# A change to a kernel

A Trainium2 kernel in Tile for eight cores. Each change is traced through the code before it is run; then its result is given, and at the end why.

## The inputs

From the reference program:

~~~python
kernel_name = 'mk_hybrid_d1_jaxref_r8_8b538b'
~~~

The reference program's inputs, by name, type and shape, before any split over the cores:

~~~text
L0_attn_a_x: bfloat16 [2, 1024, 128]
L0_attn_a_Wq: bfloat16 [128, 128]
L0_attn_a_Wk: bfloat16 [128, 128]
L0_attn_a_Wv: bfloat16 [128, 128]
L0_attn_a_Wo: bfloat16 [128, 128]
L0_attn_a_bo: bfloat16 [128]
L0_attn_b_Wq: bfloat16 [128, 128]
L0_attn_b_bq: bfloat16 [128]
L0_attn_b_Wk: bfloat16 [128, 128]
L0_attn_b_bk: bfloat16 [128]
L0_attn_b_Wv: bfloat16 [128, 128]
L0_attn_b_bv: bfloat16 [128]
L0_attn_b_Wo: bfloat16 [128, 128]
L0_attn_b_bo: bfloat16 [128]
L0_attn_b_gamma: bfloat16 [128]
L0_attn_b_beta: bfloat16 [128]
L0_ffn_router_w: bfloat16 [128, 8]
L0_ffn_router_b: bfloat16 [8]
L0_ffn_w1: bfloat16 [8, 128, 1024]
L0_ffn_w2: bfloat16 [8, 512, 128]
~~~

## The kernel

This version passes the check below. Parts that the changes do not touch are left out, as marked.

~~~python
import numpy as np
import concourse.bass as bass
from concourse import mybir
BF = mybir.dt.bfloat16
F32 = mybir.dt.float32
ACT = mybir.ActivationFunctionType
ALU = mybir.AluOpType
AX = mybir.AxisListType
ENG = mybir.EngineType
GROUPS = [list(range(8))]
P = 128
LNEXP = "natural_log_exp_and_others"
ISQ = float(1.0 / np.sqrt(8.0))
SHIFT = 1.15
C_ID, C_CAUSAL, C_SUB, C_C8, C_C448, C_E64, C_THR, C_TH3, C_IND, C_SEL, C_N = 0, 128, 256, 260, 268, 276, 284, 308, 332, 348, 364
def input_shard_spec():
    return {"L0_attn_a_x": ("core_a", None, None)}
def _const_table():
    k = np.arange(P)
    t = np.zeros((P, C_N), np.float32)
    t[:, C_ID:C_ID + 128] = np.eye(P)
    t[:, C_CAUSAL:C_CAUSAL + 128] = k[:, None] <= k[None, :]
    for s in range(4):
        t[:96, C_SUB + s] = (k[:96] % 32) // 8 == s
        t[96 + s, C_SUB + s] = 1.0
    e = np.arange(8)
    t[:, C_C8:C_C8 + 8] = 8 - e
    t[:, C_C448:C_C448 + 8] = 448 - 64 * e
    t[:, C_E64:C_E64 + 8] = 64 * e
    t[:, C_THR:C_THR + 24] = np.tile(64.0 * np.arange(1, 4), 8)
    t[:, C_TH3:C_TH3 + 24] = np.repeat(np.arange(3), 8)
    t[:, C_IND:C_IND + 16] = k[:, None] // 8 == np.arange(16)[None, :]
    for g in range(4):
        for s in range(4):
            t[4 * g + s, C_SEL + 4 * g + s] = -1.0
    return t
def _core_table():
    t = np.zeros((4, P, 3), np.float32)
    c = np.arange(P) // 32
    for j in range(4):
        t[j, :, 0] = c < j
        t[j, :, 1] = -(c >= j).astype(np.float32)
        t[j, :, 2] = -256.0 * (4 - j) + 1e-5
    return t.reshape(4 * P, 3)
def kernel(tc, ins, outs):
    with tc.manual_schedule(engines={ENG.PE, ENG.Activation, ENG.DVE, ENG.Pool, ENG.SP}):
        _kernel(tc, ins, outs)
def _kernel(tc, ins, outs):
# ... lines 49 to 51 left out
    V, S, T, G = nc.vector, nc.scalar, nc.tensor, nc.gpsimd
    D = nc.sync
    const_d = nc.inline_tensor(_const_table())
    core_d = nc.inline_tensor(_core_table())
    with tc.sbuf_pool(name="w", bufs=1) as w, tc.sbuf_pool(name="act", bufs=1) as a, tc.sbuf_pool(name="rot", bufs=4) as rot:
        pid = D.partition_id()
        jj = D.snap(pid & 3)
        x_sb = w.tile([P, 8, P], BF, name="x_sb")
        D.dma_start(out=x_sb[:], in_=x[0].rearrange("(p b) c -> p b c", b=8))
        xo_sb = w.tile([P, 2, P], BF, name="xo_sb")
        D.dma_start(out=xo_sb[:], in_=x[0, bass.ds(jj * 256, 256), :].rearrange("(b p) c -> p b c", p=P))
        wa = w.tile([P, 4, P], BF, name="wa")
        cst = w.tile([P, C_N], F32, name="cst")
        S.dma_start(out=cst[:], in_=const_d[:, :])
# ... lines 66 to 68 left out
        ct = w.tile([P, 3], F32, name="ct")
        D.dma_start(out=ct[:], in_=core_d[bass.ds(jj * 128, 128), :])
        xr_sb = w.tile([P, 2, P], BF, name="xr_sb")
        D.dma_start(out=xr_sb[:], in_=x[0, bass.ds(jj * 256, 256), :].rearrange("(p b) c -> p b c", b=2))
        def bcast_row(name, key, n):
            t = w.tile([P, n], BF, name=name)
            D.dma_start(out=t[:], in_=ins[key][:].rearrange("(o n) -> o n", o=1).broadcast_to([P, n]))
            return t
        bo_a = bcast_row("bo_a", "L0_attn_a_bo", P)
        rw = w.tile([P, 8], BF, name="rw")
        D.dma_start(out=rw[:], in_=ins["L0_ffn_router_w"][:, :])
        rb = bcast_row("rb", "L0_ffn_router_b", 8)
        w1 = w.tile([P, 8, 1024], BF, name="w1")
        w2 = w.tile([P, 8, 4, P], BF, name="w2")
# ... lines 83 to 85 left out
        wb = w.tile([P, 4, P], BF, name="wb")
        for i, n in enumerate(("Wq", "Wk", "Wv", "Wo")):
            D.dma_start(out=wb[:, i, :], in_=ins["L0_attn_b_" + n][:, :])
        bq1 = w.tile([1, P], BF, name="bq1")
        D.dma_start(out=bq1[:], in_=ins["L0_attn_b_bq"][:].rearrange("(o n) -> o n", o=1))
        bv = w.tile([P, 1], BF, name="bv")
# ... lines 92 to 97 left out
        sub = cst[:, C_SUB:C_SUB + 4]
        c8 = cst[:, C_C8:C_C8 + 8]
        c448 = cst[:, C_C448:C_C448 + 8]
        thr = cst[:, C_THR:C_THR + 24]
        th3 = cst[:, C_TH3:C_TH3 + 24]
        warm = w.tile([P, 512], BF, name="warm")
        V.memset(warm[:], 0.0)
        eps = w.tile([P, 1], F32, name="eps")
        V.memset(eps[:], 1e-5)
        ones32 = w.tile([P, P], F32, name="ones32")
        V.memset(ones32[:], 1.0)
        at = a.tile([P, 2, 256], F32, name="at")
        V.memset(at[:, 1, 0:128], 0.0)
        xm = a.tile([P, 8, 129], F32, name="xm")
        V.memset(xm[:, :, 128:129], 1.0)
        ones_b = w.tile([P, 256], BF, name="ones_b")
        G.memset(ones_b[:], 1.0)
        ones24 = w.tile([P, 24], F32, name="ones24")
        G.memset(ones24[:], 1.0)
        scan = [a.tile([P, 25], F32, name="scan%d" % i) for i in range(2)]
        for i in range(2):
            G.memset(scan[i][:, 0:1], 0.0)
        kst = w.tile([P, 4, 1024], BF, name="kst")
        vst = w.tile([P, 8, 16, 17], BF, name="vst")
        slot_id = w.tile([P, 704], mybir.dt.float16, name="slot_id")
        G.iota(slot_id[:], pattern=[[1, 704]], base=0, channel_multiplier=0, allow_small_or_imprecise_dtypes=True)
        G.memset(kst[96:100, :, :], 1.0)
        G.memset(vst[:, :, :, 16:17], 1.0)
        def warm_pe(ps, n):
            for _ in range(n):
                T.matmul(ps, warm[:, 0:128], warm[:, 0:ps.shape[-1]], start=True, stop=True)
        def rstd(var, tag, nb, scale=1.0):
            lnv = a.tile([P, nb], F32, name="lnv_" + tag)
            r = a.tile([P, nb], F32, name="r_" + tag)
            S.activation(lnv[:], var, ACT.Ln, bias=eps[:], scale=scale)
            S.activation(r[:], lnv[:], ACT.Exp, scale=-0.5)
            return r
        def stats2(srcs, tag):
            st = a.tile([P, 2, 6], F32, name="st_" + tag)
            mv = a.tile([P, 2, 2], F32, name="mv_" + tag)
            for b in range(2):
                V.bn_stats(st[:, b, :], srcs[b])
                V.bn_aggr(mv[:, b, :], st[:, b, :])
            return mv
        def ln_apply(dst, src, mv, r, b):
            V.tensor_scalar(dst, src, mv[:, b, 0:1], r[:, b:b + 1], ALU.subtract, ALU.mult)
        with tc.psum_pool(name="psA", bufs=1) as pa:
            wps = pa.tile([P, 512], F32, name="wps")
            warm_pe(wps[:], 8)
            ident_b = w.tile([P, P], BF, name="ident_b")
            V.tensor_copy(ident_b[:], ident)
            ab_ps = pa.tile([P, 2, P], F32, name="ab_ps", tag="ab_ps")
            ab = w.tile([P, 2, P], F32, name="ab")
            T.matmul(ab_ps[:, 0, :], wa[:, 0, :], wa[:, 1, :], start=True, stop=True)
            S.activation(ab[:, 0, :], ab_ps[:, 0, :], ACT.Copy, scale=0.01)
            warm_pe(wps[:], 4)
            mvo = stats2([xo_sb[:, 0, :], xo_sb[:, 1, :]], "o")
            ro = rstd(mvo[:, :, 1], "o", 2)
            st8 = a.tile([P, 8, 6], F32, name="st8")
            for b in range(8):
                V.bn_stats(st8[:, b, :], x_sb[:, b, :])
                if b == 2:
                    xon = a.tile([P, 2, P], F32, name="xon")
                    for q in range(2):
                        ln_apply(xon[:, q, :], xo_sb[:, q, :], mvo, ro, q)
            xoT_ps = pa.tile([P, 256], F32, name="xoT_ps")
            for b in range(2):
                T.transpose(xoT_ps[:, b * P:(b + 1) * P], xon[:, b, :], ident)
            xoT = a.tile([P, 256], F32, name="xoT")
            S.copy(xoT[:], xoT_ps[:])
            mean = a.tile([P, 8], F32, name="mean8")
            dm = a.tile([P, 8], F32, name="dm8")
            var = a.tile([P, 8], F32, name="var8")
# ... lines 171 to 177 left out
            g_ps = pa.tile([P, 256], F32, name="g_ps")
            T.matmul(g_ps[:], ab[:, 0, :], xoT[:], start=True, stop=True)
            gT = a.tile([P, 256], F32, name="gT")
            S.copy(gT[:], g_ps[:])
            wr = a.tile([P, 8], F32, name="wr8")
            V.tensor_scalar(wr[:], r8[:], ct[:, 0:1], None, ALU.mult)
            wn = a.tile([P, 8], F32, name="wn8")
# ... lines 185 to 190 left out
            ur = a.tile([P, 8], F32, name="ur8")
            un = a.tile([P, 8], F32, name="un8")
            uh = a.tile([P, 2, 8], BF, name="uh8")
            uns = a.tile([P, 1], F32, name="uns")
# ... lines 195 to 198 left out
            at_ps = pa.tile([P, 2, 256], F32, name="at_ps")
            m_ps = pa.tile([P, 129], F32, name="m_ps")
# ... lines 201 to 208 left out
            s_ps = pa.tile([P, 1], F32, name="s_ps")
# ... lines 210 to 213 left out
            d_ps = pa.tile([P, 2], F32, name="d_ps", tag="wps")
            m_sb = a.tile([P, 129], F32, name="m_sb")
            S.copy(m_sb[:], m_ps[:])
            s_sb = a.tile([P, 1], F32, name="s_sb")
            V.tensor_copy(s_sb[:], s_ps[:])
            tp = pa.tile([P, P], BF, name="woT_ps", tag="s_ps")
            T.transpose(tp[:], wa[:, 3, :], ident_b[:])
            woT = w.tile([P, P], BF, name="woT")
            V.tensor_copy(woT[:], tp[:])
            n_ps = pa.tile([P, 256], F32, name="n_ps")
# ... lines 224 to 228 left out
            xob = a.tile([P, 2, P], F32, name="xob")
            for b in range(2):
                G.tensor_tensor(xob[:, b, :], xr_sb[:, b, :], bo_a[:], ALU.add)
            numT = a.tile([P, 256], F32, name="numT")
# ... lines 233 to 237 left out
            den = a.tile([P, 2], F32, name="den")
            V.tensor_scalar(den[:], d_ps[:], ct[:, 2:3], None, ALU.add)
            rden = a.tile([P, 2], F32, name="rden")
            V.reciprocal(rden[:], den[:])
            y_ps = [pa.tile([P, P], F32, name="y_ps%d" % b, tag=("ab_ps", "s_ps")[b]) for b in range(2)]
            x1 = a.tile([P, 2, P], F32, name="x1")
# ... lines 244 to 247 left out
        ind_b = w.tile([P, 16], BF, name="ind_b")
        wqk = w.tile([P, 2, 4, 3, 32], BF, name="wqk")
        rw32 = w.tile([P, 8], F32, name="rw32")
        upper_b = w.tile([P, P], BF, name="upper_b")
        e64_b = w.tile([1, 8], BF, name="e64_b")
        wo32 = w.tile([P, P], F32, name="wo32")
        sel_b = w.tile([16, 16], BF, name="sel_b")
        sub_b = w.tile([P, 4], BF, name="sub_b")
        wk2 = w.tile([P, P], F32, name="wk2")
        wkh = w.tile([P, 16], F32, name="wkh")
        bqr = w.tile([1, 4, 3, 32], BF, name="bqr")
        fb = {}
        def early_consts():
            G.tensor_copy(rw32[:], rw[:])
            G.tensor_tensor(upper_b[:], causal, ident, ALU.subtract)
            G.tensor_copy(e64_b[:], cst[0:1, C_E64:C_E64 + 8])
        def late_consts():
            for k in range(3):
                G.tensor_copy(wqk[:, 0, :, k, :], wb[:, 0, :].rearrange("p (g i) -> p g i", g=4))
                G.tensor_copy(wqk[:, 1, :, k, :], wb[:, 1, :].rearrange("p (g i) -> p g i", g=4))
                G.tensor_copy(bqr[:, :, k, :], bq1[:].rearrange("p (g i) -> p g i", g=4))
            G.tensor_copy(wo32[:], wb[:, 3, :])
            G.tensor_copy(sel_b[:], cst[0:16, C_SEL:C_SEL + 16])
            G.tensor_copy(sub_b[:], sub)
            G.tensor_tensor(wk2[:], wb[:, 1, :], wb[:, 1, :], ALU.mult)
        def ffn(xin, tag, hl, res, mid=None):
            nk = 2 if hl else 1
            sc = scan[0 if hl else 1]
            with tc.psum_pool(name="psF" + tag, bufs=1, reuse_waits="tile") as pf, tc.psum_pool(name="psG" + tag, bufs=2, reuse_waits="tile") as pg:
                yA_ps = pf.tile([P, 4, P], F32, name="yA_ps", tag="b2")
                t_ps = pf.tile([P, 2, P], F32, name="t_ps", tag="b0")
                lg_ps = pf.tile([P, 2, 8], F32, name="lg_ps", tag="b1")
                rt_ps = pf.tile([P, 5, 8], F32, name="rt_ps", tag="b3")
                tT = a.tile([P, 2, P], F32, name="tT_" + tag)
                st = a.tile([P, 2, 6], F32, name="st_" + tag)
                mv = a.tile([P, 2, 2], F32, name="mv_" + tag)
# ... lines 284 to 289 left out
                for b in range(2):
# ... lines 291 to 293 left out
                lg = a.tile([P, 2, 8], F32, name="lg_" + tag)
                lt = a.tile([P, 2, 8], F32, name="lt_" + tag)
                mx = a.tile([P, 2], F32, name="mx_" + tag)
                key = a.tile([P, 2, 8], F32, name="key_" + tag)
                km = a.tile([P, 2], F32, name="km_" + tag)
                oh = a.tile([P, 2, 8], BF, name="oh_" + tag)
                nmr = a.tile([P, 2], F32, name="nmr_" + tag)
                V.scalar_tensor_tensor(nmr[:], mv[:, :, 0], -1.0, r[:], ALU.mult, ALU.mult)
                xnf = a.tile([P, 2, P], F32, name="xnf_" + tag)
                xh = a.tile([P, nk, 2, P], BF, name="xh_" + tag)
# ... lines 304 to 319 left out
                nmx = a.tile([P, 2], F32, name="nmx_" + tag)
                ex = a.tile([P, 2, 8], F32, name="ex_" + tag)
                prob = a.tile([P, 2], F32, name="prob_" + tag)
# ... lines 323 to 326 left out
                warm_pe(yA_ps[:].rearrange("p a b -> p (a b)"), 6)
                one = ones_b[:, 0:128]
                T.matmul(rt_ps[:, 0, :], one, oh[:, 0, :], start=True, stop=False)
                T.matmul(rt_ps[:, 0, :], one, oh[:, 1, :], start=False, stop=True)
                T.matmul(rt_ps[:, 1, :], upper_b[:], oh[:, 0, :], start=True, stop=True)
# ... lines 332 to 336 left out
                T.matmul(rt_ps[:, 4, :], upper_b[:], oh[:, 1, :], start=False, stop=False)
                T.matmul(rt_ps[:, 4, :], one[0:1, :], e64_b[:], start=False, stop=True)
                warm_pe(yA_ps[:].rearrange("p a b -> p (a b)"), 8)
                ov = a.tile([P, 8, 3], F32, name="ov_" + tag)
                dd = a.tile([P, 8], F32, name="dd_" + tag)
                sl = a.tile([P, 2, 8], F32, name="sl_" + tag)
                slot = a.tile([P, 2], F32, name="slot_" + tag)
# ... lines 344 to 350 left out
                disp = a.tile([P, 2, 704], BF, name="disp_" + tag)
                for b in range(2):
                    V.tensor_scalar(disp[:, b, :], slot_id[:], slot[:, b:b + 1], None, ALU.is_equal)
                oc = a.tile([1, 3, 8], F32, name="oc_" + tag)
                oe = a.tile([1, 3], F32, name="oe_" + tag)
                oi = a.tile([1, 3], mybir.dt.int32, name="oi_" + tag)
                V.tensor_tensor(oc[:], sc[0:1, 3:25:3].unsqueeze(1).broadcast_to([1, 3, 8]), th3[0:1].rearrange("p (a b) -> p a b", a=3), ALU.is_le)
                V.tensor_reduce(oe[:], oc[:], AX.X, ALU.add)
                V.tensor_scalar(oi[:], oe[:], 7.0, None, ALU.min)
                V.reciprocal(prob[:], prob[:])
                xs = a.tile([P, nk, 704], BF, name="xs_" + tag)
                xa_ps = [pf.tile([P, 512], F32, name="xa_ps%d" % k, tag="b%d" % (4 + k)) for k in range(nk)]
                xb_ps = pf.tile([P, nk, 192], F32, name="xb_ps", tag="b3")
# ... lines 364 to 369 left out
                if hl:
# ... lines 371 to 377 left out
                dA_ps = pf.tile([P, 4, 2, P], BF, name="dA_ps", tag="b0")
                dB_ps = pf.tile([64, 3, 2, P], BF, name="dB_ps", tag="b1")
                dT = a.tile([P, 7, 2, P], BF, name="dT_" + tag)
                def make_dT():
                    for b in range(2):
                        for c in range(4):
                            T.transpose(dA_ps[:, c, b, :], disp[:, b, c * P:(c + 1) * P], ident_b[:])
                        for c in range(3):
                            T.transpose(dB_ps[:, c, b, :], disp[:, b, 512 + c * 64:512 + (c + 1) * 64], ident_b[:])
                yB_ps = pf.tile([64, 3, P], F32, name="yB_ps", tag="b3")
                regs = {}
                u_of = {}
                def up_mm(j):
                    h_ps = pg.tile([P, 8, 64], F32, name="h_ps")
                    xsl = xs[:, :, j * 64:(j + 1) * 64]
                    for ch in range(8):
                        if j < 8:
                            wt = w1[:, j, ch * P:(ch + 1) * P]
                        else:
                            wt = w1[:, bass.ds(regs[j], 1), ch * P:(ch + 1) * P].rearrange("p a b -> p (a b)")
                        for k in range(nk):
                            T.matmul(h_ps[:, ch, :], wt, xsl[:, k, :], start=(k == 0), stop=(k == nk - 1))
                    return h_ps
                def up_act(j, h_ps):
                    si = rot.tile([P, 256], F32, name="si")
                    S.activation(si[:], h_ps[:, 0:4, :].rearrange("p a b -> p (a b)"), ACT.Silu)
                    u = rot.tile([P, nk, 256], BF, name="u%d" % nk)
                    gg = h_ps[:, 4:8, :].rearrange("p a b -> p (a b)")
                    if hl:
                        u32 = rot.tile([P, 256], F32, name="u32")
                        V.tensor_tensor(u32[:], si[:], gg, ALU.mult)
                        S.copy(u[:, 0, :], u32[:])
                        V.tensor_tensor(u[:, 1, :], u32[:], u[:, 0, :], ALU.subtract)
                    else:
                        V.tensor_tensor(u[:, 0, :], si[:], gg, ALU.mult)
                    u_of[j] = u
                def down(js):
                    for ch in range(4):
                        for k in range(nk):
                            for j in js:
                                if j < 8:
                                    o = yA_ps[64 * (j % 2):64 * (j % 2) + 64, j // 2, :]
                                    wt = w2[:, j, ch, :]
                                else:
                                    o = yB_ps[:, j - 8, :]
                                    wt = w2[:, bass.ds(regs[j], 1), ch, :].rearrange("p a b -> p (a b)")
                                T.matmul(o, u_of[j][:, k, ch * 64:(ch + 1) * 64], wt, start=(ch == 0 and k == 0), stop=(ch == 3 and k == nk - 1))
                ys = a.tile([P, nk, 7, P], BF, name="ys_" + tag)
                def evac(sl_rows, c0, c1, src):
                    S.copy(ys[0:sl_rows, 0, c0:c1, :], src)
                    if hl:
                        V.tensor_tensor(ys[0:sl_rows, 1, c0:c1, :], src, ys[0:sl_rows, 0, c0:c1, :], ALU.subtract)
                o_ps = [pf.tile([P, P], F32, name="o_ps%d" % b, tag="b%d" % (4 + b)) for b in range(2)]
                def combine(c, first, last):
                    rows = P if c < 4 else 64
                    for b in range(2):
                        for k in range(nk):
                            T.matmul(o_ps[b][:], dT[0:rows, c, b, :], ys[0:rows, k, c, :], start=(first and k == 0), stop=(last and k == nk - 1))
                hs = {}
                for step in ("u0", "u1", "a0", "t", "u2", "a1", "u3", "a2", "x", "d0", "u4", "a3", "e0", "u5", "a4", "d2", "u6", "a5", "e2", "u7", "a6",
                             "d4", "r", "u8", "a7", "e4", "u9", "a8", "d6", "u10", "a9", "e6", "d8", "c0", "c2", "a10", "d9", "c4", "c6", "d10"):
                    kind = step[0]
                    j = int(step[1:]) if len(step) > 1 else 0
                    if kind == "u":
                        hs[j] = up_mm(j)
                    elif kind == "a":
                        up_act(j, hs[j])
                        if j == 10:
                            S.preload_act_table_set(LNEXP)
                    elif kind == "t":
                        make_dT()
                    elif kind == "x":
                        V.tensor_copy(dT[:, 0:4, :, :], dA_ps[:])
                        S.copy(dT[0:64, 4:7, :, :], dB_ps[:])
                    elif kind == "d":
                        down((j, j + 1) if j < 8 else (j,))
                    elif kind == "r":
                        for q in range(8, 11):
                            regs[q] = T.value_load(oi[0:1, q - 8:q - 7], min_val=0, max_val=7)
                    elif kind == "e":
                        evac(P, j // 2, j // 2 + 1, yA_ps[:, j // 2:j // 2 + 1, :])
                    elif kind == "c":
                        combine(j // 2, j == 0, False)
                if mid is not None:
                    mid()
                evac(64, 4, 7, yB_ps[:])
                for c in range(4, 7):
                    combine(c, False, c == 6)
# ... lines 466 to 468 left out
        x2 = a.tile([P, 2, P], F32, name="x2")
        ffn([x1[:, b, :] for b in range(2)], "1", True, [x2[:, b, :] for b in range(2)], mid=late_consts)
        pidv = V.partition_id()
        av = V.snap(pidv & 4)
        ag_all = a.tile([P, 8, 512], BF, name="ag_all")
        qst = w.tile([P, 4, 4, 256], BF, name="qst")
        xb = a.tile([P, 4, 512], BF, name="xb")
        xn3 = a.tile([P, 2, P], F32, name="xn3")
        xT3 = a.tile([P, 2, 256], BF, name="xT3")
        ctxn = a.tile([P, 2, P], F32, name="ctxn")
        rz = a.tile([P, 2, 16], F32, name="rz")
        with tc.psum_pool(name="psC", bufs=1) as psc, tc.psum_pool(name="psK", bufs=1) as pk, tc.sbuf_pool(name="pt", bufs=12) as ppt:
            c_ps = [psc.tile([P, 16, 17], F32, name="c_ps%d" % qb) for qb in range(2)]
            with tc.psum_pool(name="psQ", bufs=1) as pq:
                mv = stats2([x2[:, 0, :], x2[:, 1, :]], "B")
                r = rstd(mv[:, :, 1], "B", 2)
                t_ps = pq.tile([P, 256], F32, name="t_ps")
                for b in range(2):
                    ln_apply(xn3[:, b, :], x2[:, b, :], mv, r, b)
                    T.transpose(t_ps[:, b * P:(b + 1) * P], xn3[:, b, :], ident)
                S.copy(xT3[:, 0, :], t_ps[:])
                V.tensor_tensor(xT3[:, 1, :], t_ps[:], xT3[:, 0, :], ALU.subtract)
                V.tensor_reduce(wkh[:], wk2[:].rearrange("p (h d) -> p h d", h=16), AX.X, ALU.add)
                n_ps = pq.tile([P, 256], F32, name="nq_ps")
                T.matmul(n_ps[:, 0:16], ones32[:], wkh[:], start=True, stop=True)
                V.scalar_tensor_tensor(ind_b[:], n_ps[:, 0:16], SHIFT * SHIFT, cst[:, C_IND:C_IND + 16], ALU.mult, ALU.mult)
                q_ps = pq.tile([P, 4, 256], F32, name="q_ps")
# ... lines 496 to 502 left out
                qsq = a.tile([P, 256], BF, name="qsq")
# ... lines 504 to 510 left out
                lnc = a.tile([16, 256], F32, name="lnc")
                cc_b = a.tile([16, 256], BF, name="cc_b")
                S.activation(lnc[:], n_ps[0:16, :], ACT.Ln, bias=eps[0:16, :])
                S.activation(cc_b[:], lnc[:], ACT.Exp, scale=0.5)
                qrep = a.tile([P, 4, 256], BF, name="qrep")
                for g in range(4):
                    T.matmul(q_ps[96:100, g, :], sel_b[:, 4 * g:4 * g + 4], cc_b[:], start=True, stop=True, tile_position=(0, 96))
                for g in range(4):
                    S.copy(qrep[0:100, g, :], q_ps[0:100, g, :])
                    V.tensor_tensor(qrep[32:64, g, :], q_ps[32:64, g, :], qrep[32:64, g, :], ALU.subtract)
                    if g == 0:
                        for s in range(4):
                            V.tensor_scalar(qst[0:100, g, s, :], qrep[0:100, g, :], sub[0:100, s:s + 1], None, ALU.mult)
            with tc.psum_pool(name="psS", bufs=2) as pss:
                for i in range(4):
                    V.tensor_copy(xb[:, i, :], ag_all[:, bass.ds(av + i, 1), :].rearrange("p a b -> p (a b)"))
                k_tiles = {}
                def k_mm(g):
                    k_ps = pk.tile([P, 2, 512], F32, name="k_ps")
                    for i in range(2):
                        for k in range(2):
                            T.matmul(k_ps[0:96, i, :], wqk[:, 1, g, :, :].rearrange("p a b -> p (a b)"), xb[:, 2 * i:2 * i + 2, k * 256:(k + 1) * 256],
                                     start=(k == 0), stop=(k == 1))
                    k_tiles[g] = k_ps
                def k_evac(g, i, eng):
                    k_ps = k_tiles[g]
                    kk = kst[:, g, i * 512:(i + 1) * 512]
                    if eng == "S":
                        S.copy(kk[0:96], k_ps[0:96, i, :])
                    else:
                        V.tensor_copy(kk[0:96], k_ps[0:96, i, :])
                    V.tensor_tensor(kk[64:96], k_ps[64:96, i, :], kk[64:96], ALU.subtract)
                def v_stack(half):
                    v_ps = pk.tile([P, 4, P], F32, name="v_ps", tag="k_ps")
                    for q in range(4):
                        kb = half * 4 + q
                        o = (kb % 2) * P
                        for k in range(2):
                            T.matmul(v_ps[:, q, :], xb[:, kb // 2, k * 256 + o:k * 256 + o + P], wb[:, 2, :], start=(k == 0), stop=(k == 1))
                    for q in range(4):
                        kb = half * 4 + q
                        vp = v_ps[:, q, :].rearrange("p (h d) -> p h d", h=16)
                        V.tensor_copy(vst[:, kb, :, 0:8], vp)
                        V.tensor_tensor(vst[:, kb, :, 8:16], vp, vst[:, kb, :, 0:8], ALU.subtract)
                def q_mask(g):
                    for s in range(4):
                        V.tensor_scalar(qst[0:100, g, s, :], qrep[0:100, g, :], sub[0:100, s:s + 1], None, ALU.mult)
                def score(g, pr, kp):
                    s_ps = pss.tile([P, 2, 512], F32, name="s_ps")
                    for i in range(2):
                        kb = kp * 2 + i
                        T.matmul(s_ps[:, i, :], kst[0:100, g, kb * P:(kb + 1) * P],
                                 qst[0:100, g, 2 * pr:2 * pr + 2, :].rearrange("p a b -> p (a b)"), start=True, stop=True)
                    pt = ppt.tile([P, 2, 512], BF, name="pt")
                    S.activation(pt[:], s_ps[:], ACT.Exp, scale=ISQ)
                    return pt
                def pv(g, pr, tiles, s, qb):
                    h = g * 4 + pr * 2 + s
                    for kb in range(8):
                        T.matmul(c_ps[qb][:, h, :], tiles[kb // 2][:, kb % 2, s * 256 + qb * P:s * 256 + (qb + 1) * P],
                                 vst[:, kb, h, :], start=(kb == 0), stop=(kb == 7))
                def ctx_part(qb, h0, h1):
                    n = h1 - h0
                    cx = rot.tile([P, 16, 8], F32, name="cx")
                    V.reciprocal(rz[:, qb, h0:h1], c_ps[qb][:, h0:h1, 16])
                    V.tensor_reduce(cx[:, 0:n, :], c_ps[qb][:, h0:h1, 0:16].rearrange("p h (t d) -> p h d t", t=2), AX.X, ALU.add)
                    V.tensor_tensor(ctxn[:, qb, :].rearrange("p (h d) -> p h d", h=16)[:, h0:h1, :], cx[:, 0:n, :],
                                    rz[:, qb, h0:h1].unsqueeze(2).broadcast_to([P, n, 8]), ALU.mult)
                k_mm(0)
                k_evac(0, 0, "S")
                k_evac(0, 1, "S")
                prev = None
                for g in range(4):
                    for pr in range(2):
                        tiles = []
                        for kp in range(4):
                            tiles.append(score(g, pr, kp))
                            if g == 0 and pr == 0:
                                if kp == 0:
                                    v_stack(0)
                                elif kp == 2:
                                    v_stack(1)
                            elif prev is not None:
                                pv(*prev, kp // 2, kp % 2)
                            if pr == 0 and kp == 3 and g < 3:
                                k_mm(g + 1)
                                k_evac(g + 1, 0, "V")
                                k_evac(g + 1, 1, "V")
                                q_mask(g + 1)
                            if g == 3 and pr == 0 and kp == 3:
                                for qb in range(2):
                                    ctx_part(qb, 0, 12)
# ... lines 603 to 608 left out
        with tc.psum_pool(name="psE", bufs=1) as pe:
            bb_ps = pe.tile([P, P], F32, name="bb_ps")
            T.matmul(bb_ps[:], bv[:].broadcast_to([P, P]), wb[:, 3, :], start=True, stop=True)
            xnb = a.tile([P, 2, P], F32, name="xnb")
            bob = a.tile([P, P], F32, name="bob")
            V.tensor_tensor(bob[:], bb_ps[:], bo_b[:], ALU.add)
            x2b = a.tile([P, 2, P], F32, name="x2b")
            cT_ps = [pe.tile([P, P], F32, name="cT_ps%d" % b) for b in range(2)]
            o_ps = [pe.tile([P, P], F32, name="o_ps%d" % b) for b in range(2)]
            cT = a.tile([P, 2, P], F32, name="cT")
            y = a.tile([P, 2, P], F32, name="yB")
            st = a.tile([P, 2, 6], F32, name="st_Y")
            mv = a.tile([P, 2, 2], F32, name="mv_Y")
            x3 = a.tile([P, 2, P], F32, name="x3")
            x3g = a.tile([P, 2, P], F32, name="x3g")
# ... lines 624 to 640 left out
        xf = a.tile([P, 2, P], BF, name="xf")
        ffn([x3[:, b, :] for b in range(2)], "2", False, [xf[:, b, :] for b in range(2)])
        fin = a.tile([P, 8, 256], BF, name="fin")
# ... lines 644 to 649 left out
~~~

## The check

Each version is built for the chip and then run in the instruction-level simulator with its race detector on. The run must end, and the outputs must be finite and agree with the reference within bounds. A version can fail by a data race, a semaphore race, a deadlock, NaN or inf, wrong values, a read of memory that it has not written, or a refusal by the build. The simulator fills memory that was never written with NaN and refuses most reads of bytes that still belong to an earlier tile. Tile gives a tile its slot at its first write; tiles of one tag take their slots in the order in which the code first writes them, while other ready work may be reordered; a deadlock over slots is found when the kernel is built.

## Change 1, to the kernel above

~~~diff
--- before.py
+++ after.py
@@ -12,7 +12,7 @@
 LNEXP = "natural_log_exp_and_others"
 ISQ = float(1.0 / np.sqrt(8.0))
 SHIFT = 1.15
-C_ID, C_CAUSAL, C_SUB, C_C8, C_C448, C_E64, C_THR, C_TH3, C_IND, C_SEL, C_N = 0, 128, 256, 260, 268, 276, 284, 308, 332, 348, 364
+C_ID, C_CAUSAL, C_SUB, C_C8, C_C448, C_E64, C_THR, C_TH3, C_IND, C_SEL, C_PW, C_N = 0, 128, 256, 260, 268, 276, 284, 308, 332, 348, 364, 367
 def input_shard_spec():
     return {"L0_attn_a_x": ("core_a", None, None)}
 def _const_table():
@@ -30,6 +30,7 @@
     t[:, C_THR:C_THR + 24] = np.tile(64.0 * np.arange(1, 4), 8)
     t[:, C_TH3:C_TH3 + 24] = np.repeat(np.arange(3), 8)
     t[:, C_IND:C_IND + 16] = k[:, None] // 8 == np.arange(16)[None, :]
+    t[:, C_PW:C_PW + 3] = 8.0 ** np.arange(3)
     for g in range(4):
         for s in range(4):
             t[4 * g + s, C_SEL + 4 * g + s] = -1.0
@@ -54,6 +55,8 @@
     const_d = nc.inline_tensor(_const_table())
     core_d = nc.inline_tensor(_core_table())
     with tc.sbuf_pool(name="w", bufs=1) as w, tc.sbuf_pool(name="act", bufs=1) as a, tc.sbuf_pool(name="rot", bufs=4) as rot:
+        warm = w.tile([P, 512], BF, name="warm")
+        V.memset(warm[:], 0.0)
         pid = D.partition_id()
         jj = D.snap(pid & 3)
         x_sb = w.tile([P, 8, P], BF, name="x_sb")
@@ -100,8 +103,8 @@
         c448 = cst[:, C_C448:C_C448 + 8]
         thr = cst[:, C_THR:C_THR + 24]
         th3 = cst[:, C_TH3:C_TH3 + 24]
-        warm = w.tile([P, 512], BF, name="warm")
-        V.memset(warm[:], 0.0)
+        pidv = V.partition_id()
+        av = V.snap(pidv & 4)
         eps = w.tile([P, 1], F32, name="eps")
         V.memset(eps[:], 1e-5)
         ones32 = w.tile([P, P], F32, name="ones32")
@@ -143,14 +146,14 @@
             V.tensor_scalar(dst, src, mv[:, b, 0:1], r[:, b:b + 1], ALU.subtract, ALU.mult)
         with tc.psum_pool(name="psA", bufs=1) as pa:
             wps = pa.tile([P, 512], F32, name="wps")
-            warm_pe(wps[:], 8)
+            warm_pe(wps[:], 9)
             ident_b = w.tile([P, P], BF, name="ident_b")
             V.tensor_copy(ident_b[:], ident)
             ab_ps = pa.tile([P, 2, P], F32, name="ab_ps", tag="ab_ps")
             ab = w.tile([P, 2, P], F32, name="ab")
             T.matmul(ab_ps[:, 0, :], wa[:, 0, :], wa[:, 1, :], start=True, stop=True)
             S.activation(ab[:, 0, :], ab_ps[:, 0, :], ACT.Copy, scale=0.01)
-            warm_pe(wps[:], 4)
+            warm_pe(wps[:], 5)
             mvo = stats2([xo_sb[:, 0, :], xo_sb[:, 1, :]], "o")
             ro = rstd(mvo[:, :, 1], "o", 2)
             st8 = a.tile([P, 8, 6], F32, name="st8")
@@ -163,6 +166,7 @@
             xoT_ps = pa.tile([P, 256], F32, name="xoT_ps")
             for b in range(2):
                 T.transpose(xoT_ps[:, b * P:(b + 1) * P], xon[:, b, :], ident)
+            warm_pe(wps[:], 1)
             xoT = a.tile([P, 256], F32, name="xoT")
             S.copy(xoT[:], xoT_ps[:])
             mean = a.tile([P, 8], F32, name="mean8")
@@ -177,6 +181,7 @@
             V.tensor_scalar(mean[:], mean[:], 0.5, None, ALU.mult)
             g_ps = pa.tile([P, 256], F32, name="g_ps")
             T.matmul(g_ps[:], ab[:, 0, :], xoT[:], start=True, stop=True)
+            warm_pe(wps[:], 4)
             gT = a.tile([P, 256], F32, name="gT")
             S.copy(gT[:], g_ps[:])
             wr = a.tile([P, 8], F32, name="wr8")
@@ -261,7 +266,7 @@
             G.tensor_copy(rw32[:], rw[:])
             G.tensor_tensor(upper_b[:], causal, ident, ALU.subtract)
             G.tensor_copy(e64_b[:], cst[0:1, C_E64:C_E64 + 8])
-        def late_consts():
+        def late_consts(pf):
             for k in range(3):
                 G.tensor_copy(wqk[:, 0, :, k, :], wb[:, 0, :].rearrange("p (g i) -> p g i", g=4))
                 G.tensor_copy(wqk[:, 1, :, k, :], wb[:, 1, :].rearrange("p (g i) -> p g i", g=4))
@@ -270,6 +275,10 @@
             G.tensor_copy(sel_b[:], cst[0:16, C_SEL:C_SEL + 16])
             G.tensor_copy(sub_b[:], sub)
             G.tensor_tensor(wk2[:], wb[:, 1, :], wb[:, 1, :], ALU.mult)
+            V.tensor_reduce(wkh[:], wk2[:].rearrange("p (h d) -> p h d", h=16), AX.X, ALU.add)
+            nw_ps = pf.tile([P, 16], F32, name="nw_ps", tag="b1")
+            T.matmul(nw_ps[:], ones32[:], wkh[:], start=True, stop=True)
+            V.scalar_tensor_tensor(ind_b[:], nw_ps[:], SHIFT * SHIFT, cst[:, C_IND:C_IND + 16], ALU.mult, ALU.mult)
         def ffn(xin, tag, hl, res, mid=None):
             nk = 2 if hl else 1
             sc = scan[0 if hl else 1]
@@ -287,6 +296,7 @@
                 T.matmul(rt_ps[:, 0, :], ones32[:], rw32[:], start=True, stop=True)
                 for b in range(2):
                     T.matmul(lg_ps[:, b, :], tT[:, b, :], rw32[:], start=True, stop=True)
+                warm_pe(yA_ps[:].rearrange("p a b -> p (a b)"), 8)
                 for b in range(2):
                     V.bn_stats(st[:, b, :], xin[b])
                     V.bn_aggr(mv[:, b, :], st[:, b, :])
@@ -324,7 +334,6 @@
                 for b in range(2):
                     S.activation(ex[:, b, :], lg[:, b, :], ACT.Exp, bias=nmx[:, b:b + 1], accum_out=prob[:, b:b + 1])
                 S.preload_act_table(ACT.Silu)
-                warm_pe(yA_ps[:].rearrange("p a b -> p (a b)"), 6)
                 one = ones_b[:, 0:128]
                 T.matmul(rt_ps[:, 0, :], one, oh[:, 0, :], start=True, stop=False)
                 T.matmul(rt_ps[:, 0, :], one, oh[:, 1, :], start=False, stop=True)
@@ -336,7 +345,7 @@
                 T.matmul(rt_ps[:, 4, :], one, oh[:, 0, :], start=True, stop=False)
                 T.matmul(rt_ps[:, 4, :], upper_b[:], oh[:, 1, :], start=False, stop=False)
                 T.matmul(rt_ps[:, 4, :], one[0:1, :], e64_b[:], start=False, stop=True)
-                warm_pe(yA_ps[:].rearrange("p a b -> p (a b)"), 8)
+                warm_pe(yA_ps[:].rearrange("p a b -> p (a b)"), 6)
                 ov = a.tile([P, 8, 3], F32, name="ov_" + tag)
                 dd = a.tile([P, 8], F32, name="dd_" + tag)
                 sl = a.tile([P, 2, 8], F32, name="sl_" + tag)
@@ -353,10 +362,12 @@
                     V.tensor_scalar(disp[:, b, :], slot_id[:], slot[:, b:b + 1], None, ALU.is_equal)
                 oc = a.tile([1, 3, 8], F32, name="oc_" + tag)
                 oe = a.tile([1, 3], F32, name="oe_" + tag)
-                oi = a.tile([1, 3], mybir.dt.int32, name="oi_" + tag)
+                op = a.tile([1, 3], F32, name="op_" + tag)
+                oi = a.tile([1, 1], mybir.dt.int32, name="oi_" + tag)
                 V.tensor_tensor(oc[:], sc[0:1, 3:25:3].unsqueeze(1).broadcast_to([1, 3, 8]), th3[0:1].rearrange("p (a b) -> p a b", a=3), ALU.is_le)
                 V.tensor_reduce(oe[:], oc[:], AX.X, ALU.add)
-                V.tensor_scalar(oi[:], oe[:], 7.0, None, ALU.min)
+                V.scalar_tensor_tensor(op[:], oe[:], 7.0, cst[0:1, C_PW:C_PW + 3], ALU.min, ALU.mult)
+                V.tensor_reduce(oi[:], op[:], AX.X, ALU.add)
                 V.reciprocal(prob[:], prob[:])
                 xs = a.tile([P, nk, 704], BF, name="xs_" + tag)
                 xa_ps = [pf.tile([P, 512], F32, name="xa_ps%d" % k, tag="b%d" % (4 + k)) for k in range(nk)]
@@ -367,6 +378,8 @@
                 for k in range(nk):
                     for b in range(2):
                         T.matmul(xb_ps[:, k, :], xh[:, k, b, :], disp[:, b, 512:704], start=(b == 0), stop=(b == 1))
+                packed = T.value_load(oi[0:1, 0:1], min_val=0, max_val=511)
+                regs = {8 + q: T.snap((packed >> (3 * q)) & 7) for q in range(3)}
                 if hl:
                     for q in range(2):
                         S.copy(xs[:, 0, q * 256:(q + 1) * 256], xa_ps[0][:, q * 256:(q + 1) * 256])
@@ -385,7 +398,6 @@
                         for c in range(3):
                             T.transpose(dB_ps[:, c, b, :], disp[:, b, 512 + c * 64:512 + (c + 1) * 64], ident_b[:])
                 yB_ps = pf.tile([64, 3, P], F32, name="yB_ps", tag="b3")
-                regs = {}
                 u_of = {}
                 def up_mm(j):
                     h_ps = pg.tile([P, 8, 64], F32, name="h_ps")
@@ -398,19 +410,21 @@
                         for k in range(nk):
                             T.matmul(h_ps[:, ch, :], wt, xsl[:, k, :], start=(k == 0), stop=(k == nk - 1))
                     return h_ps
+                u32_of = {}
                 def up_act(j, h_ps):
                     si = rot.tile([P, 256], F32, name="si")
                     S.activation(si[:], h_ps[:, 0:4, :].rearrange("p a b -> p (a b)"), ACT.Silu)
-                    u = rot.tile([P, nk, 256], BF, name="u%d" % nk)
+                    u_of[j] = rot.tile([P, nk, 256], BF, name="u%d" % nk)
                     gg = h_ps[:, 4:8, :].rearrange("p a b -> p (a b)")
                     if hl:
-                        u32 = rot.tile([P, 256], F32, name="u32")
-                        V.tensor_tensor(u32[:], si[:], gg, ALU.mult)
-                        S.copy(u[:, 0, :], u32[:])
-                        V.tensor_tensor(u[:, 1, :], u32[:], u[:, 0, :], ALU.subtract)
+                        u32_of[j] = rot.tile([P, 256], F32, name="u32")
+                        V.tensor_tensor(u32_of[j][:], si[:], gg, ALU.mult)
                     else:
-                        V.tensor_tensor(u[:, 0, :], si[:], gg, ALU.mult)
-                    u_of[j] = u
+                        V.tensor_tensor(u_of[j][:, 0, :], si[:], gg, ALU.mult)
+                def split(j):
+                    if hl:
+                        S.copy(u_of[j][:, 0, :], u32_of[j][:])
+                        V.tensor_tensor(u_of[j][:, 1, :], u32_of[j][:], u_of[j][:, 0, :], ALU.subtract)
                 def down(js):
                     for ch in range(4):
                         for k in range(nk):
@@ -428,48 +442,53 @@
                     if hl:
                         V.tensor_tensor(ys[0:sl_rows, 1, c0:c1, :], src, ys[0:sl_rows, 0, c0:c1, :], ALU.subtract)
                 o_ps = [pf.tile([P, P], F32, name="o_ps%d" % b, tag="b%d" % (4 + b)) for b in range(2)]
-                def combine(c, first, last):
-                    rows = P if c < 4 else 64
-                    for b in range(2):
-                        for k in range(nk):
-                            T.matmul(o_ps[b][:], dT[0:rows, c, b, :], ys[0:rows, k, c, :], start=(first and k == 0), stop=(last and k == nk - 1))
-                hs = {}
-                for step in ("u0", "u1", "a0", "t", "u2", "a1", "u3", "a2", "x", "d0", "u4", "a3", "e0", "u5", "a4", "d2", "u6", "a5", "e2", "u7", "a6",
-                             "d4", "r", "u8", "a7", "e4", "u9", "a8", "d6", "u10", "a9", "e6", "d8", "c0", "c2", "a10", "d9", "c4", "c6", "d10"):
-                    kind = step[0]
-                    j = int(step[1:]) if len(step) > 1 else 0
-                    if kind == "u":
-                        hs[j] = up_mm(j)
-                    elif kind == "a":
-                        up_act(j, hs[j])
-                        if j == 10:
-                            S.preload_act_table_set(LNEXP)
-                    elif kind == "t":
+                def combine(cs, first, last):
+                    n = 0
+                    for k in range(nk):
+                        for c in cs:
+                            rows = P if c < 4 else 64
+                            for b in range(2):
+                                T.matmul(o_ps[b][:], dT[0:rows, c, b, :], ys[0:rows, k, c, :], start=(first and n == 0), stop=(last and n == nk * len(cs) - 1))
+                            n += 1
+                seq = [0, 1, 2, 3, 8, 9, 10, 4, 5, 6, 7]
+                downs = {3: [(0, 1)], 5: [(2, 3)], 6: [(8,)], 7: [(9,)], 8: [(10,)], 10: [(4, 5)]}
+                evacs = {5: 0, 7: 1, 9: 4}
+                prev = None
+                for i, j in enumerate(seq):
+                    h = up_mm(j)
+                    up_act(j, h)
+                    if prev is not None:
+                        split(prev)
+                    prev = j
+                    if i == 1:
                         make_dT()
-                    elif kind == "x":
+                    if i == 2:
                         V.tensor_copy(dT[:, 0:4, :, :], dA_ps[:])
+                    if i == 3:
                         S.copy(dT[0:64, 4:7, :, :], dB_ps[:])
-                    elif kind == "d":
-                        down((j, j + 1) if j < 8 else (j,))
-                    elif kind == "r":
-                        for q in range(8, 11):
-                            regs[q] = T.value_load(oi[0:1, q - 8:q - 7], min_val=0, max_val=7)
-                    elif kind == "e":
-                        evac(P, j // 2, j // 2 + 1, yA_ps[:, j // 2:j // 2 + 1, :])
-                    elif kind == "c":
-                        combine(j // 2, j == 0, False)
-                if mid is not None:
-                    mid()
-                evac(64, 4, 7, yB_ps[:])
-                for c in range(4, 7):
-                    combine(c, False, c == 6)
+                    for d in downs.get(i, ()):
+                        down(d)
+                    c = evacs.get(i)
+                    if c == 4:
+                        evac(64, 4, 7, yB_ps[:])
+                    elif c is not None:
+                        evac(P, c, c + 1, yA_ps[:, c:c + 1, :])
+                    if i == 9 and mid is not None:
+                        mid(pf)
+                split(prev)
+                S.preload_act_table_set(LNEXP)
+                evac(P, 2, 3, yA_ps[:, 2:3, :])
+                combine((0, 1), True, False)
+                down((6, 7))
+                combine((4, 5, 6), False, False)
+                combine((2,), False, False)
+                evac(P, 3, 4, yA_ps[:, 3:4, :])
+                combine((3,), False, True)
                 for b in range(2):
                     V.scalar_tensor_tensor(res[b], o_ps[b][:], prob[:, b:b + 1], xin[b], ALU.mult, ALU.add)
         early_consts()
         x2 = a.tile([P, 2, P], F32, name="x2")
         ffn([x1[:, b, :] for b in range(2)], "1", True, [x2[:, b, :] for b in range(2)], mid=late_consts)
-        pidv = V.partition_id()
-        av = V.snap(pidv & 4)
         ag_all = a.tile([P, 8, 512], BF, name="ag_all")
         qst = w.tile([P, 4, 4, 256], BF, name="qst")
         xb = a.tile([P, 4, 512], BF, name="xb")
@@ -479,20 +498,21 @@
         rz = a.tile([P, 2, 16], F32, name="rz")
         with tc.psum_pool(name="psC", bufs=1) as psc, tc.psum_pool(name="psK", bufs=1) as pk, tc.sbuf_pool(name="pt", bufs=12) as ppt:
             c_ps = [psc.tile([P, 16, 17], F32, name="c_ps%d" % qb) for qb in range(2)]
+            def q_mask(g, eng):
+                for s in range(4):
+                    eng.tensor_scalar(qst[0:100, g, s, :], qrep[0:100, g, :], sub[0:100, s:s + 1], None, ALU.mult)
             with tc.psum_pool(name="psQ", bufs=1) as pq:
                 mv = stats2([x2[:, 0, :], x2[:, 1, :]], "B")
                 r = rstd(mv[:, :, 1], "B", 2)
                 t_ps = pq.tile([P, 256], F32, name="t_ps")
+                q_ps = pq.tile([P, 4, 256], F32, name="q_ps")
+                warm_pe(q_ps[:, 0:2, :].rearrange("p a b -> p (a b)"), 7)
                 for b in range(2):
                     ln_apply(xn3[:, b, :], x2[:, b, :], mv, r, b)
                     T.transpose(t_ps[:, b * P:(b + 1) * P], xn3[:, b, :], ident)
                 S.copy(xT3[:, 0, :], t_ps[:])
                 V.tensor_tensor(xT3[:, 1, :], t_ps[:], xT3[:, 0, :], ALU.subtract)
-                V.tensor_reduce(wkh[:], wk2[:].rearrange("p (h d) -> p h d", h=16), AX.X, ALU.add)
                 n_ps = pq.tile([P, 256], F32, name="nq_ps")
-                T.matmul(n_ps[:, 0:16], ones32[:], wkh[:], start=True, stop=True)
-                V.scalar_tensor_tensor(ind_b[:], n_ps[:, 0:16], SHIFT * SHIFT, cst[:, C_IND:C_IND + 16], ALU.mult, ALU.mult)
-                q_ps = pq.tile([P, 4, 256], F32, name="q_ps")
                 qf_ps = t_ps
                 T.matmul(qf_ps[:], wb[:, 0, :], xT3[:, 0, :], start=True, stop=False)
                 T.matmul(qf_ps[:], bq1[:], ones_b[0:1, :], start=False, stop=True)
@@ -515,46 +535,47 @@
                 qrep = a.tile([P, 4, 256], BF, name="qrep")
                 for g in range(4):
                     T.matmul(q_ps[96:100, g, :], sel_b[:, 4 * g:4 * g + 4], cc_b[:], start=True, stop=True, tile_position=(0, 96))
+                warm_pe(c_ps[0][:].rearrange("p a b -> p (a b)"), 10)
                 for g in range(4):
                     S.copy(qrep[0:100, g, :], q_ps[0:100, g, :])
                     V.tensor_tensor(qrep[32:64, g, :], q_ps[32:64, g, :], qrep[32:64, g, :], ALU.subtract)
-                    if g == 0:
-                        for s in range(4):
-                            V.tensor_scalar(qst[0:100, g, s, :], qrep[0:100, g, :], sub[0:100, s:s + 1], None, ALU.mult)
+                q_mask(0, V)
+                for g in range(1, 4):
+                    q_mask(g, G)
             with tc.psum_pool(name="psS", bufs=2) as pss:
+                kps = pk.tile([P, 4, 256], F32, name="k_ps")
                 for i in range(4):
                     V.tensor_copy(xb[:, i, :], ag_all[:, bass.ds(av + i, 1), :].rearrange("p a b -> p (a b)"))
+                    for k in range(2):
+                        T.matmul(kps[0:96, i, :], wqk[:, 1, 0, :, :].rearrange("p a b -> p (a b)"), xb[:, i, k * 256:(k + 1) * 256], start=(k == 0), stop=(k == 1))
+                def k0_evac(i):
+                    kk = kst[:, 0, i * 256:(i + 1) * 256]
+                    S.copy(kk[0:96], kps[0:96, i, :])
+                    V.tensor_tensor(kk[64:96], kps[64:96, i, :], kk[64:96], ALU.subtract)
                 k_tiles = {}
                 def k_mm(g):
-                    k_ps = pk.tile([P, 2, 512], F32, name="k_ps")
+                    k_ps = pk.tile([P, 2, 512], F32, name="k_ps2", tag="k_ps")
                     for i in range(2):
                         for k in range(2):
                             T.matmul(k_ps[0:96, i, :], wqk[:, 1, g, :, :].rearrange("p a b -> p (a b)"), xb[:, 2 * i:2 * i + 2, k * 256:(k + 1) * 256],
                                      start=(k == 0), stop=(k == 1))
                     k_tiles[g] = k_ps
-                def k_evac(g, i, eng):
+                def k_evac(g, i):
                     k_ps = k_tiles[g]
                     kk = kst[:, g, i * 512:(i + 1) * 512]
-                    if eng == "S":
-                        S.copy(kk[0:96], k_ps[0:96, i, :])
-                    else:
-                        V.tensor_copy(kk[0:96], k_ps[0:96, i, :])
+                    V.tensor_copy(kk[0:96], k_ps[0:96, i, :])
                     V.tensor_tensor(kk[64:96], k_ps[64:96, i, :], kk[64:96], ALU.subtract)
-                def v_stack(half):
-                    v_ps = pk.tile([P, 4, P], F32, name="v_ps", tag="k_ps")
+                def v_mm(v_ps, half):
                     for q in range(4):
                         kb = half * 4 + q
                         o = (kb % 2) * P
                         for k in range(2):
-                            T.matmul(v_ps[:, q, :], xb[:, kb // 2, k * 256 + o:k * 256 + o + P], wb[:, 2, :], start=(k == 0), stop=(k == 1))
-                    for q in range(4):
-                        kb = half * 4 + q
-                        vp = v_ps[:, q, :].rearrange("p (h d) -> p h d", h=16)
-                        V.tensor_copy(vst[:, kb, :, 0:8], vp)
-                        V.tensor_tensor(vst[:, kb, :, 8:16], vp, vst[:, kb, :, 0:8], ALU.subtract)
-                def q_mask(g):
-                    for s in range(4):
-                        V.tensor_scalar(qst[0:100, g, s, :], qrep[0:100, g, :], sub[0:100, s:s + 1], None, ALU.mult)
+                            T.matmul(v_ps[:, half, q, :], xb[:, kb // 2, k * 256 + o:k * 256 + o + P], wb[:, 2, :], start=(k == 0), stop=(k == 1))
+                def v_evac(v_ps, half):
+                    ks = slice(half * 4, half * 4 + 4)
+                    vp = v_ps[:, half, :, :].rearrange("p q (h d) -> p q h d", h=16)
+                    V.tensor_copy(vst[:, ks, :, 0:8], vp)
+                    V.tensor_tensor(vst[:, ks, :, 8:16], vp, vst[:, ks, :, 0:8], ALU.subtract)
                 def score(g, pr, kp):
                     s_ps = pss.tile([P, 2, 512], F32, name="s_ps")
                     for i in range(2):
@@ -576,27 +597,31 @@
                     V.tensor_reduce(cx[:, 0:n, :], c_ps[qb][:, h0:h1, 0:16].rearrange("p h (t d) -> p h d t", t=2), AX.X, ALU.add)
                     V.tensor_tensor(ctxn[:, qb, :].rearrange("p (h d) -> p h d", h=16)[:, h0:h1, :], cx[:, 0:n, :],
                                     rz[:, qb, h0:h1].unsqueeze(2).broadcast_to([P, n, 8]), ALU.mult)
-                k_mm(0)
-                k_evac(0, 0, "S")
-                k_evac(0, 1, "S")
                 prev = None
                 for g in range(4):
                     for pr in range(2):
                         tiles = []
+                        first = g == 0 and pr == 0
                         for kp in range(4):
+                            if first and kp == 0:
+                                for i in range(3):
+                                    k0_evac(i)
                             tiles.append(score(g, pr, kp))
-                            if g == 0 and pr == 0:
-                                if kp == 0:
-                                    v_stack(0)
-                                elif kp == 2:
-                                    v_stack(1)
+                            if first and kp == 0:
+                                k0_evac(3)
+                            if first:
+                                if kp == 2:
+                                    v_ps = pk.tile([P, 2, 4, P], F32, name="v_ps", tag="k_ps")
+                                    v_mm(v_ps, 0)
+                                    v_mm(v_ps, 1)
+                                    v_evac(v_ps, 0)
+                                    v_evac(v_ps, 1)
                             elif prev is not None:
+                                if pr == 1 and kp == 0 and g < 3:
+                                    k_mm(g + 1)
+                                    k_evac(g + 1, 0)
+                                    k_evac(g + 1, 1)
                                 pv(*prev, kp // 2, kp % 2)
-                            if pr == 0 and kp == 3 and g < 3:
-                                k_mm(g + 1)
-                                k_evac(g + 1, 0, "V")
-                                k_evac(g + 1, 1, "V")
-                                q_mask(g + 1)
                             if g == 3 and pr == 0 and kp == 3:
                                 for qb in range(2):
                                     ctx_part(qb, 0, 12)
~~~

### Trace

1. The hunks in order:
 - Table: `C_PW` adds three columns at 364..366; `C_N` is 367.
 - `warm` and its memset move up; `pidv`/`av` move to the head on V.
 - psA: `warm_pe(wps, …)` counts change and calls are added.
 - `late_consts(pf)` gains `wkh`, `nw_ps` (tag "b1") and `ind_b`.
 - ffn warm counts on `yA_ps` change.
 - Router: `op` is new, `oi` is [1,1], one `value_load`, three `snap`s.
 - `up_act` is cut into `up_act` and `split`; `combine` takes a list; the step order is new.
 - psQ: `q_ps` is declared earlier with 7 warms; the `wkh` block goes; 10 warms on `c_ps[0]`; `q_mask(1..3, G)`.
 - psS: `kps`, `k0_evac`, `k_ps2`, `v_ps` [P,2,4,P] under tag "k_ps"; `k_mm` moves.

2. Constants. Does each new column have a writer before its read? `t[:, C_PW:C_PW + 3] = 8.0 ** np.arange(3)` gives 1, 8, 64, and `S.dma_start(out=cst[:], in_=const_d[:, :])` loads all 367 columns. Closed. `warm` keeps its name and is still set before the first `warm_pe`. `av` is a snapped register, so its later use is good.

3. psA warms. `d_ps` reuses tag "wps" and is declared after the last added warm. `wps` has only PE writers, so the slot frees. No cycle.

4. `nw_ps` on "b1". Earlier holders are `lg_ps` and `dB_ps`. `dB_ps` is last read by `S.copy(dT[0:64, 4:7, :, :], dB_ps[:])` at i == 3; `mid(pf)` runs at i == 9. Its chain is G `wk2`, V `wkh`, PE matmul, V `ind_b`; G waits only for `wb`. `ind_b` is complete before attention B. Closed.

5. Packed index. With `oe` = (2, 7, 8): min 7 gives 2, 7, 7; times 1, 8, 64 is 2 + 56 + 448 = 506. 506 & 7 = 2, 506 >> 3 = 63 & 7 = 7, 506 >> 6 = 7. The maximum is 511, matching `max_val=511`. The masks bound each index to 7 for `w1` and `w2`.
 Is `V.tensor_reduce(oi[:], op[:], AX.X, ALU.add)` legal with an int32 output? The input is fp32, VectorE computes in fp32, and 511 is exact. The old code already wrote int32 from a VectorE op. A builder check on accumulation could object to a non-fp32 output; nothing printed shows such a check for int32, and the Trainium skill does not say. This stays a residual risk.

6. `u` slots, 4 deep. Positions 0..10 hold `seq` = 0,1,2,3,8,9,10,4,5,6,7.
 - hl: position p is first written by `split` in trip p+1. Position 4 (trip 5) needs `down((0,1))` at trip 3; position 6 (trip 7) needs `down((2,3))` at trip 5; position 8 (trip 9) needs `down((8,))` at trip 6; position 10 (after the loop) needs `down((10,))` at trip 8. All are earlier in the code.
 - Not hl: position p is written in trip p, before that trip's downs. Position 6 (trip 6) needs trip 5; position 8 needs trip 6; position 10 needs trip 8. All hold.
 - Does each down read a split `u`? `down((8,))` at trip 6 reads position 4, split in trip 5; `down((4,5))` at trip 10 reads positions 7 and 8, split in trips 8 and 9; `down((6,7))` follows the last `split(prev)`. Holds.
 - `u32` of position p is read in trip p+1 and its slot reused in p+4. `h_ps` with two slots needs `up_act` of trip i-2, which is already issued.

7. ffn PSUM groups. `down((4,5))` writes `yA_ps` column block 2, j=4 on partitions 0–63 and j=5 on 64–127, so the two open groups lie in different quadrants. The Trainium skill's PSUM page says a first matmul clears written bits, not data, over bank × quadrants; earlier blocks are finished groups, so their data stays. yB's three groups run one after another.
 `evac(P, 2, 3, …)` follows trip 10's down, and PE's `down((6, 7))` in the same bank is ordered behind it by Tile's bank tracking. `o_ps`: start only at n == 0 of `combine((0, 1), True, False)`, once per b; stop at n == nk·1 − 1 in `combine((3,), …)`. Blocks 0,1,4,5,6,2,3 are each summed once, after their evac: 0 at trip 5, 1 at 7, 4–6 at 9.

8. psQ/psS banks. psC 2 + psK 2 + psQ (1 + 1 + 2) = 8; later psS 2·2, again 8. The first `q_ps` warm covers 512 columns, one bank. `c_ps[0]` viewed flat is 272 columns, 1088 bytes, one bank; `pv` begins each head with start, so the zeros vanish.
 Removing the `n_ps[:, 0:16]` matmul leaves `n_ps[0:16, :]` to be written in the left-out lines 504 to 510, as it had to be for its 256 columns before.

9. G masks. `qst`, `qrep` and `sub` are SBUF, legal for GpSimd. Are all rows written? `q_ps[0:96]` comes from left-out lines, 96:100 from `sel_b`; `qrep[0:100]` by S then V. Tile adds the cross-engine waits, and each G op stays on its own partitions. Scores for g = 1 need `qst` much later. Holds.

10. Tag "k_ps" with one buffer. Does the default tag come from `name`? `bcast_row` makes several live tiles under variable `t` with bufs=1, so it must; `kps` with name "k_ps" shares the slot.
 Order: `kps`, `v_ps` (first trip pair, kp == 2), then `k_ps2` at g = 0, 1, 2 with pr == 1, kp == 0. `k0_evac(0..2)` precede score 0 and `k0_evac(3)` follows it, all before `v_mm`; `v_evac` precedes `k_mm(1)`. S issues copy 3 behind the Exp of score 0, which depends only on issued matmuls. Score kp reads 256 columns at kp·256, the same width as `k0_evac(kp)`. No cycle and no unwritten column. `k_mm(g + 1)` comes a full pr pass before score(g+1, 0, 0).

11. `v_evac` forms [P,4,16,8]; `vst` has q step 272 = 16·17, so q and h fold. One PSUM input per VectorE op. `pv` first runs in (0, 1), after both evacs, and column 16 has its memset. Legal.

12. Weighing. Slots, groups and first writers all close. The riskiest new access is the packed `oi` read on PE, closed by the `& 7` masks and `max_val=511`; its int32 reduce is the one place a build refusal could arise, and it is only a possibility. The forecast is a pass.

Verdict before the run: it passes the check (chance of passing: 66 in 100).

### Result

The version was refused by the build.

~~~text
ValueError: Not accumulating in float32! This might be a precision bug. Fix or silence `with nc.allow_low_precision(reason=...):`
~~~

## Trying a fix

Step 5 named this refusal as a risk. "Not accumulating in float32" fits the new `V.tensor_reduce(oi[:], op[:], AX.X, ALU.add)`, whose `oi` is int32. The sum needs a float32 home, then a separate conversion. The other printed add reductions, into `oe`, `wkh` and `cx`, already have it.

~~~diff
--- before.py
+++ after.py
@@ -368,5 +368,7 @@
                 V.tensor_reduce(oe[:], oc[:], AX.X, ALU.add)
                 V.scalar_tensor_tensor(op[:], oe[:], 7.0, cst[0:1, C_PW:C_PW + 3], ALU.min, ALU.mult)
-                V.tensor_reduce(oi[:], op[:], AX.X, ALU.add)
+                osum = a.tile([1, 1], F32, name="osum_" + tag)
+                V.tensor_reduce(osum[:], op[:], AX.X, ALU.add)
+                V.tensor_copy(oi[:], osum[:])
                 V.reciprocal(prob[:], prob[:])
                 xs = a.tile([P, nk, 704], BF, name="xs_" + tag)
~~~

The add now ends in a float32 `osum` and only a copy writes the int32 `oi`; sums up to 511 are exact in both. The packed load, the shifts and the masks are unchanged. The new tile holds 4 bytes per partition before padding, and its name is made unique by `tag`. What remains is a fault that the refusal hid, in the snapped indices, the new step order or the shared PSUM tags, none of which has been run. A pass is the likelier outcome. Chance of passing: 77 in 100.

The patched version passed the check.

The pass confirms that the int32 output of the add reduction was the build's one objection, and that the check finds no second fault behind it; the patched version was not run on a chip. The patch cures the fault for the check: the sum is made in F32 and then converted. It keeps the packed load, the shifts and the masks, and adds only one small tile and one VectorE instruction to each of the two `ffn` calls.

## Why change 1 failed

The rule comes from the message: the builder refuses an add reduction whose output tile is not float32, whatever the values are, unless the code silences it with `nc.allow_low_precision(reason=...)`. The Trainium skill adds that VectorE computes in fp32 and is exact for integers below 2^24, so the sum itself was safe. Before the change the add reduction went into `oe`, an F32 tile, and `oi` was written by `V.tensor_scalar(oi[:], oe[:], 7.0, None, ALU.min)`, which is no reduction.

On a chip. The build refuses this version, so no program exists and nothing reaches a chip.

The trace in hindsight. Step 5 went wrong in its weighing. It put the right question and even named a builder check on accumulation. It then leaned on "The old code already wrote int32 from a VectorE op" and left the matter as "a residual risk". That earlier op was a `tensor_scalar` min, so it said nothing about a reduction with add. That nothing printed showed such a check for int32 was too weak a ground as well, since the check lists "a refusal by the build" among the ways to fail. Its packing arithmetic, 506 and 511, is right.

Step 12 again called the refusal only a possibility, though the patched version differs from the failing one only in how this sum reaches `oi`. Two smaller statements are inexact, and nothing turns on them. In step 4, G does not wait only for `wb`, since other copies in `late_consts` read `bq1` and `cst`. In step 10, `k_mm(g + 1)` comes after `score(g, 1, 0)`, so three scores, not a full pr pass, lie before `score(g+1, 0, 0)`.

To carry over. When a change makes an integer tile the output of a `tensor_reduce` with add, expect the build to refuse it unless `nc.allow_low_precision(reason=...)` is in force: reduce into an F32 tile and convert with a separate copy, or silence the message where the sum is known to be exact. An int32 output of an elementwise op that passed does not show that a reduction may write one.
